# A change to a kernel

A Trainium2 kernel in raw Bass. Each change is traced through the code before it is run; then its result is given, and at the end why.

## The inputs

From the reference program:

~~~python
kernel_name = 'mk_adaln_d2_jaxref_r8_111f4b'
~~~

The reference program's inputs, by name, type and shape:

~~~text
L0_attn_x: float32 [8, 512, 128]
L0_attn_w_qkv: float32 [128, 384]
L0_attn_b_qkv: float32 [384]
L0_attn_w_proj: float32 [128, 128]
L0_attn_b_proj: float32 [128]
L0_ffn_W1: float32 [8, 256, 128]
L0_ffn_b1: float32 [8, 256]
L0_ffn_W2: float32 [8, 128, 256]
L0_ffn_b2: float32 [8, 128]
L0_ffn_Wg: float32 [8, 128]
L0_ffn_bg: float32 [8]
L0_c: float32 [8, 128]
L0_wmod: float32 [128, 768]
L1_attn_Wq: float32 [128, 768]
L1_attn_Wk: float32 [128, 768]
L1_attn_Wv: float32 [128, 1536]
L1_attn_Wg: float32 [128, 1536]
L1_attn_Wo: float32 [1536, 128]
L1_attn_conv_q: float32 [768, 4]
L1_attn_conv_k: float32 [768, 4]
L1_attn_conv_v: float32 [1536, 4]
L1_attn_Wgk: float32 [128, 12]
L1_attn_Wb: float32 [128, 12]
L1_attn_b_b: float32 [12]
L1_attn_A_log: float32 [12]
L1_attn_dt_bias: float32 [12]
L1_attn_g_norm_weight: float32 [128]
L1_ffn_router_w: float32 [128, 8]
L1_ffn_w1: float32 [128, 512]
L1_ffn_b1: float32 [512]
L1_ffn_w2: float32 [512, 128]
L1_ffn_b2: float32 [128]
L1_c: float32 [8, 128]
L1_wmod: float32 [128, 768]
~~~

## The kernel

This version passes the check below. Parts that the changes do not touch are left out, as marked.

~~~python
from contextlib import ExitStack
import concourse.bass as bass
from concourse import mybir
F32 = mybir.dt.float32
BF16 = mybir.dt.bfloat16
U32 = mybir.dt.uint32
ALU = mybir.AluOpType
ACT = mybir.ActivationFunctionType
AX = mybir.AxisListType
P = 128
MASKED = -1.0e30
ENTER, LEAVE = (0, 3), 4
# ... lines 13 to 24 stand in the diff
    "bm_ready": 6, "dt_scaled": 6, "pt_scaled": 12, "b_out": 512, "b_in": 64, "t_ready": 4, "t_out": 64, "t_in": 512, "x_zero": 1, "lv_ps": 64, "lv_16": 24,
    "lv_sb": 40, "ks_ps": 9, "r_ready": 9, "qs_ps": 12, "qse_ready": 9, "yd_ps": 12, "dl_ready": 12, "pd_ps": 12,
    "o_ready": 12, "su_ps": 6, "sd_ready": 2, "s_ready": 6, "gt_ps": 12, "gate_ready": 12, "osq_ready": 6,
    "ot_ready": 4, "of_ready": 4, "on_ready": 3, "og_ready": 3, "og_ps": 12, "ogt_ready": 12, "wo_ps": 4,
    "wo_done": 4, "rt_ps": 1, "rt_d": 1, "rt_e": 1, "rt_ready": 1, "f_ps": 4, "f_sb": 4, "f2_ps": 1,
}
def at(b, signal, k, ahead=0):
    n = IN_ROW[signal.name]
    if isinstance(b, tuple):
        pair, i = b
        return pair * (2 * n) + ((i + ahead) * n + k)
    return b * n + ahead * n + k
# ... lines 37 to 41 left out
def adaln_two_layers(nc, L0_attn_x, L0_attn_w_qkv, L0_attn_b_qkv, L0_attn_w_proj, L0_attn_b_proj, L0_ffn_W1, L0_ffn_b1,
# ... lines 43 to 46 left out
    NB, T, D = L0_attn_x.shape
    NT = T // P
# ... lines 49 to 52 left out
    NE, HID = L0_ffn_W1.shape[:2]
    HT = HID // P
# ... lines 55 to 59 left out
    HS = [slice(0, 8, 2), slice(1, 8, 2), slice(8, 12)]
# ... lines 61 to 70 left out
    with ExitStack() as ctx:
        def sb(name, shape, dt=F32):
            return ctx.enter_context(nc.sbuf_tensor(name, shape, dt))
        def dram(name, shape, dt=F32):
            return nc.dram_tensor(name, shape, dt).ap()
        banks = ctx.enter_context(nc.psum_tensor("bank", [P, 8 * 512], F32))
        PS = [banks[:, 512 * i:512 * (i + 1)] for i in range(8)]
# ... lines 78 to 89 left out
        iota8 = sb("iota8", [P, NE])
# ... lines 91 to 93 left out
        wqkv = sb("wqkv", [P, 3 * D])
        wproj = sb("wproj", [P, D])
        wo = sb("wo", [P, HD, D])
        wgate = sb("wgate", [P, HD * DV])
        w1 = sb("w1", [P, FT * P])
        w2 = sb("w2", [P, FT, D])
        wgb = sb("wgb", [P, 2 * HD])
        router0 = sb("router0", [P, NE])
        router1 = sb("router1", [P, NE])
        conv = sb("conv", [P, NCV, 4])
        bqk = sb("bqk", [P, 2])
        bv = sb("bv", [P, D])
# ... lines 106 to 109 left out
        b1e = sb("b1e", [P, NE * HT])
        b2e = sb("b2e", [NE, D])
        b1f = sb("b1f", [P, FT])
        bproj = sb("bproj", [P, D])
        b2f = sb("b2f", [P, D])
        bgate = sb("bgate", [P, NE])
        gated = sb("gated", [P, 2, D])
        wproj_g = sb("wproj_g", [P, D])
        b2e_g = sb("b2e_g", [NE, D])
        mod_t = sb("mod_t", [P, 8, NB + 1])
        mod_b = sb("mod_b", [P, 8])
        mod_0 = sb("mod_0", [P, 2])
        xin = sb("xin", [P, NT, D])
        xs = sb("xs", [P, NT, D])
        xn = sb("xn", [P, NT, D])
        h_pad = sb("h_pad", [P, 8 + T])
# ... lines 126 to 131 stand in the diff
        vq = sb("vq", [P, NQK * T + NT * HD * DV])
        qk_t = vq[:, 0:NQK * T].rearrange("p (n t) -> p n t", t=T)
        v_all = vq[:, NQK * T:].rearrange("p (c h v) -> p c h v", c=NT, h=HD)
        half = HA * T // 2
        q_stack = vq[:, 0:half].bitcast(BF16).rearrange("p (h t) -> p h t", h=HA)
        k_stack = vq[:, half:2 * half].bitcast(BF16).rearrange("p (h t) -> p h t", h=HA)
        v32 = vq[:, 2 * half:2 * half + NT * HA * 32].rearrange("p (c h d) -> p c h d", c=NT, h=HA)
        o = 2 * half + NT * HA * 32
# ... lines 140 to 193 left out
        w1t = arena[:, 8 * HW:8 * HW + NE * HT * P].rearrange("p (n m) -> p n m", m=P)
        w2t = arena[:, 8 * HW + NE * HT * P:8 * HW + 2 * NE * HT * P].rearrange("p (n m) -> p n m", m=P)
        o = 8 * HW + 2 * NE * HT * P
        hid = arena[:, o:o + 2 * HT * T].rearrange("p (i j t) -> p i j t", i=2, j=HT)
        o += 2 * HT * T
# ... lines 199 to 214 left out
        comb = sb("comb", [P, NT, NE])
        comb_t = arena[0:NE, o:o + T]
# ... lines 217 to 221 left out
        w1_bounce = dram("w1_bounce", [P, NE * HT * P])
        w2_bounce = dram("w2_bounce", [P, NE * HT * P])
        wv_rows = dram("wv_rows", [P, 2, HD * DV])
        gate_rows = dram("gate_rows", [NB, 4 * D])
# ... lines 226 to 235 left out
        xin_free, x_done, out_sent = sig("xin_free"), sig("x_done"), sig("out_sent")
        ln_var, ln_rstd, ln_xn, ln_ps, h_ready = [sig(n) for n in ("ln_var", "ln_rstd", "ln_xn", "ln_ps", "h_ready")]
        dve_step, act_step = sig("dve_step"), sig("act_step")
# ... lines 239 to 245 left out
        st_ps, p_ready, pv_ps, y_sb, yt_ps, y_norm, y2_ps, y2_sb, proj_ps = [sig(n) for n in (
            "st_ps", "p_ready", "pv_ps", "y_sb", "yt_ps", "y_norm", "y2_ps", "y2_sb", "proj_ps")]
        lg_ps, top_d, top_e, comb_ready, ct_ps, ct_sb, b2_ps, hid_ps, hid_sb, moe_ps, moe_acc = [sig(n) for n in (
            "lg_ps", "top_d", "top_e", "comb_ready", "ct_ps", "ct_sb", "b2_ps", "hid_ps", "hid_sb", "moe_ps", "moe_acc")]
        gb_ps, gb_z, gb_e, gk_ready = [sig(n) for n in ("gb_ps", "gb_z", "gb_e", "gk_ready")]
        z_ps, tap0, taps, taps_added, qkv_t, vt_ps, v_tok, vd_ps, vd_ready = [sig(n) for n in (
            "z_ps", "tap0", "taps", "taps_added", "qkv_t", "vt_ps", "v_tok", "vd_ps", "vd_ready")]
# ... lines 253 to 264 left out
        gt_ps, gate_ready, osq_ready, ot_ready, of_ready, on_ready, og_ready, og_ps, ogt_ready, wo_ps, wo_done = [
            sig(n) for n in ("gt_ps", "gate_ready", "osq_ready", "ot_ready", "of_ready", "on_ready", "og_ready", "og_ps",
                             "ogt_ready", "wo_ps", "wo_done")]
# ... lines 268 to 272 left out
        y2_bank, proj_bank = PS[4], PS[5]
        max_banks, y_bank, yt_bank = [PS[0], PS[7]], PS[5], PS[7]
        HALF = [(t, range(h, h + n)) for t, n in enumerate((8, 4, 2, 2)) for h in range(0, HG, n)]
# ... lines 276 to 280 left out
            t, hs = UNITS[u]
            a, z = unit_banks(u)
            per_bank = len(hs) // 2
            pair = banks[:, 512 * a:512 * z].rearrange("p (i w) -> p i w", i=2)
            return pair[:, :, 0:per_bank * (t + 1) * P].rearrange("p i (h w) -> p i h w", h=per_bank)
        def score_t_bank(h, i):
            return PS[(3, 4, 6)[i] if h >= HG and h % 2 == 0 else i]
        logit_bank, comb_bank, b2_bank = PS[1], PS[0], PS[1]
        rt_bank = PS[0]
        def hid_bank(n):
            return PS[2 + n % 4]
        def moe_bank(e):
            return PS[6 + e % 2]
        gb_bank = PS[1]
        LEAD_TILES = NQK + 3
        def z_slot(n):
            return n if n < LEAD_TILES else n + 1
        def z_bank(n):
            return PS[2 + z_slot(n) % 3]
        def vd_slot(c):
            return [None, LEAD_TILES, NCT + 1, NCT + 2][c]
        def vd_bank(c):
            return PS[2 + vd_slot(c) % 3] if c else PS[6]
# ... lines 304 to 369 left out
        const_loads = [
# ... lines 371 to 382 left out
            (b1e[:, :].rearrange("p (e j) -> p e j", j=HT), L0_ffn_b1.rearrange("e (j p) -> p e j", p=P)),
# ... lines 384 to 388 left out
        w1raw = arena[:, 0:NE * HT * P].rearrange("p (n m) -> p n m", m=P)
        w2raw = arena[:, NE * HT * P:2 * NE * HT * P].rearrange("p (n m) -> p n m", m=P)
        wmod = arena[:, 2 * NE * HT * P:2 * NE * HT * P + 12 * D].rearrange("p (l j d) -> p l j d", l=2, j=6)
# ... lines 392 to 398 left out
        const_loads += [
            (tap_rows, L1_attn_conv_v[(HD - VD) * DV:HD * DV, :].rearrange("n k -> (n k)").partition_broadcast(P)),
            (wv_raw[:, 0, :], L1_attn_Wv),
            (w1raw.rearrange("p (e j) d -> p e j d", j=HT), L0_ffn_W1.rearrange("e (j p) d -> p e j d", p=P)),
            (w2raw.rearrange("p (e j) m -> p e j m", j=HT), L0_ffn_W2.rearrange("e o (j m) -> o e j m", m=P)),
        ]
        first_loads = [
            (c_t[:, 0, :], L0_c.rearrange("b d -> d b")), (c_t[:, 1, :], L1_c.rearrange("b d -> d b")),
            (wmod[:, 0], L0_wmod.rearrange("p (j d) -> p j d", j=6)), (wmod[:, 1], L1_wmod.rearrange("p (j d) -> p j d", j=6)),
            (wqkv[:, :], L0_attn_w_qkv), (bqk[:, :], L0_attn_b_qkv[0:2 * D].rearrange("(s m) -> m s", s=2)),
            (bv[:, :], L0_attn_b_qkv[2 * D:3 * D].partition_broadcast(P)),
        ]
        FIRST_LOADS, CONSTS = 16 * len(first_loads), 16 * len(const_loads)
        NW = NE * HT
# ... lines 413 to 415 left out
        def _(pe):
# ... lines 417 to 420 left out
            for i, (l, j) in enumerate([(l, j) for l in range(2) for j in (0, 1, 3, 4)]):
                mm(PS[0][:, i * NB:(i + 1) * NB], wmod[:, l, j, :], c_t[:, l, :], start=True, stop=True)
            for l in range(2):
                last = mm(PS[1][0:NB, l * 2 * D:(l + 1) * 2 * D].rearrange("b (j d) -> b j d", j=2), c_t[:, l, :],
# ... lines 425 to 429 left out
            def transpose_norm(b, k):
                for t in range(NT):
                    if t % 2 == 0:
                        pe.wait_ge(ln_xn, at(b, ln_xn, 2 * k + t // 2 + 1))
                    last = tr(ln_banks(k)[t // 2][:, t * P:(t + 1) * P], xn[:, t, :], ident[:, :])
                    if t % 2:
                        last.then_inc(ln_ps, 1)
            def enter_norm(b, ahead):
                transpose_norm(b, ENTER[ahead])
            def enter_qkv(b, ahead):
                pe.wait_ge(h_ready, at(b, h_ready, 2 * ENTER[ahead] + 2))
                if ahead:
                    pe.wait_ge(gate_ready, at(b, gate_ready, NG * (NT - 1)))
                for i in range(2):
                    mm(qk_banks[i][:, :], wqkv[:, i * D:(i + 1) * D], h_0, start=True, stop=True).then_inc(qk_ps, 1)
                for t in range(NT):
                    last = mm(v_bank[:, t * D:(t + 1) * D], h_0[:, t * P:(t + 1) * P], wqkv[:, 2 * D:3 * D], start=True, stop=True)
# ... lines 447 to 485 left out
            with pe.Fori(0, NB // 2) as pair:
                for i_row in range(2):
                    b = (pair, i_row)
                    lowers = [0]
                    def layer_norm(k):
                        bank, n = {1: (7, 19), 2: (5, 18), LEAVE: (7, 2)}[k]
# ... lines 492 to 494 left out
                        pe.wait_ge(h_ready, at(b, h_ready, 2 * k + 2))
# ... lines 496 to 498 left out
                    def scores_t(h):
                        if h % HG == 0:
                            pe.wait_ge(m_in[h // HG], at(b, m_in[h // HG], 16))
                        for i, lot in enumerate(([0], [1], [2, 3])):
                            ps, c0 = score_t_bank(h, i), 0
                            if h > HG:
                                pe.wait_ge(p_ready, at(b, p_ready, 3 * (h - 2) + i + 1))
                            elif h == HG:
                                pe.wait_ge(s_max, at(b, s_max, 2 * NU))
                            elif h:
                                pe.wait_ge(p_ready, at(b, p_ready, 3 * (h - 1) + i + 1))
# ... lines 510 to 517 left out
                    def weigh(g):
                        if g:
                            pe.wait_ge(y_sb, at(b, y_sb, g))
# ... lines 521 to 524 left out
                        for j in range(NT):
                            if j < 3:
                                pe.wait_ge(p_ready, at(b, p_ready, 12 * g + 10 + j))
# ... lines 528 to 532 left out
                        last.then_inc(pv_ps, 1)
                    def turn(g):
                        pe.wait_ge(y_sb, at(b, y_sb, g + 1))
                        if g:
                            pe.wait_ge(y_norm, at(b, y_norm, g))
# ... lines 538 to 541 left out
                        last.then_inc(yt_ps, 1)
# ... lines 543 to 567 left out
                    turn(3)
                    ps = y2_bank
                    pe.wait_ge(y_norm, at(b, y_norm, 4))
                    for t in range(NT):
                        last = tr(ps[:, t * P:(t + 1) * P], y_tok[:, t, :], ident[:, :])
                    last.then_inc(y2_ps, 1)
                    pe.wait_ge(y2_sb, at(b, y2_sb, 1))
                    pe.wait_ge(wp_gated, at(b, wp_gated, 1))
# ... lines 576 to 582 stand in the diff
                        last = mm(ps[:, t * NE:(t + 1) * NE], h_t[:, t * P:(t + 1) * P], router0[:, :], start=True, stop=True)
                    last.then_inc(lg_ps, 1)
                    pe.wait_ge(w_in, at(b, w_in, 32))
                    def expert_in(e):
                        for j in range(HT):
                            n = e * HT + j
                            ps = hid_bank(n)
                            if n >= 4:
                                pe.wait_ge(hid_sb, at(b, hid_sb, n - 3))
                            mm(ps[:, :], w1t[:, n, :], h_t[:, :], start=True, stop=True).then_inc(hid_ps, 1)
                    def expert_out(e):
                        pe.wait_ge(hid_sb, at(b, hid_sb, HT * (e + 1)))
                        ps = moe_bank(e)
                        if e >= 2:
                            pe.wait_ge(moe_acc, at(b, moe_acc, e - 1))
                        for t in range(NT):
# ... lines 599 to 605 stand in the diff
                    ps = comb_bank
                    for t in range(NT):
                        last = tr(ps[0:NE, t * P:(t + 1) * P], comb[:, t, :], ident[:, :])
                    last.then_inc(ct_ps, 1)
                    pe.wait_ge(w2_gated, at(b, w2_gated, 1))
                    expert_out(0)
                    pe.wait_ge(ct_sb, at(b, ct_sb, 1))
                    ps = b2_bank
                    for t in range(NT):
                        last = mm(ps[:, t * D:(t + 1) * D], comb_t[0:NE, t * P:(t + 1) * P], b2e_g[:, :], start=True, stop=True)
                    last.then_inc(b2_ps, 1)
                    for e in range(1, NE):
                        if e + 1 < NE:
# ... lines 619 to 624 left out
                    last.then_inc(gb_ps, 1)
# ... lines 626 to 636 left out
                    def decays():
                        pe.wait_ge(gk_ready, at(b, gk_ready, 1))
                        steps_of = gk[:, :, :].rearrange("p c h -> p (c h)")
                        for k, mask in enumerate((upto, later, ones)):
# ... lines 641 to 643 left out
                    def slot_free(m):
                        if m == LEAD_TILES + 3:
                            pe.wait_ge(vd_ready, at(b, vd_ready, 2))
                        elif m >= 3:
                            before = m - 3 if m - 3 < LEAD_TILES else m - 4
                            pe.wait_ge(taps, at(b, taps, before + 1))
                    def tile(n):
                        slot_free(z_slot(n))
                        mm(z_bank(n)[:, :], wconv[:, n * P:(n + 1) * P], h_t[:, :], start=True, stop=True).then_inc(z_ps, 1)
# ... lines 653 to 672 left out
                    def to_rows(c, first, done, banks):
                        for i, lot in enumerate((range(0, 4), range(4, NP))):
# ... lines 675 to 707 left out
                    def key_row(g, j):
                        h = range(HD)[HS[g]][j]
                        return h, slice(DK * (h % 2), DK * (h % 2) + DK)
                    def key_products(c, banks, with_first, done, ready):
                        sl = slice(c * P, (c + 1) * P)
                        for n, (g, j) in enumerate(BY_ROWS):
# ... lines 714 to 737 left out
                    def levels(c):
# ... lines 739 to 749 left out
                        for s in range(8):
# ... lines 751 to 762 left out
                            for g in range(NL):
# ... lines 764 to 776 left out
                                for j in range(LH):
# ... lines 778 to 785 left out
                                    for q in (0, DK) if s != 4 else (0,):
                                        r = slice(q, q + DK)
                                        up, low = slice(q, q + 32), slice(q + 32, q + DK)
# ... lines 789 to 809 left out
                    def gate_proj(c):
# ... lines 811 to 814 left out
                        else:
# ... lines 816 to 818 left out
                            pe.wait_ge(wo_done, at(b, wo_done, 2))
# ... lines 820 to 822 left out
                    def state_products(c, first, done, banks):
                        sl = slice(c * P, (c + 1) * P)
                        for n, (g, j) in enumerate(BY_ROWS):
# ... lines 826 to 833 left out
                    def key_part(c):
                        pe.wait_ge(s_ready, at(b, s_ready, 2 * c))
                        if c + 1 == NT:
                            pe.wait_ge(h_ready, at(b, h_ready, 2 * ENTER[1] + 2))
# ... lines 838 to 848 left out
                    def unknowns(c):
                        if c == 2:
                            pe.wait_ge(wo_done, at(b, wo_done, 1))
# ... lines 852 to 856 left out
                        for g in range(NG):
# ... lines 858 to 862 left out
                            for j, h in enumerate(range(HD)[HS[g]]):
# ... lines 864 to 866 left out
                    def outputs(c):
                        if c + 1 < NT:
                            pe.wait_ge(kd_ready, at(b, kd_ready, c + 1))
                            for i, lot in enumerate((range(0, 4), range(4, NP))):
# ... lines 871 to 883 left out
                        for g in range(NG):
# ... lines 885 to 889 left out
                            for j, h in enumerate(range(HD)[HS[g]]):
# ... lines 891 to 904 left out
                    def project(c, lot=range(HD)):
# ... lines 906 to 908 left out
                        for h in lot:
                            last = mm(ps[:, 0:D], ogt[:, h, :], wo[:, h, :], start=(h == 0), stop=(h == HD - 1))
# ... lines 911 to 921 left out
                    pe.wait_ge(wo_done, at(b, wo_done, NT - 1))
                    scores(b, 1, 0)
                    scores(b, 1, 1)
                    layer_norm(LEAVE)
                    ps = rt_bank
                    for t in range(NT):
                        last = mm(ps[:, t * NE:(t + 1) * NE], h_t[:, t * P:(t + 1) * P], router1[:, :], start=True, stop=True)
# ... lines 929 to 937 left out
                    for t in range(NT):
                        for j in range(FT):
                            last = mm(ps[:, t * D:(t + 1) * D], hid1[:, j, t * P:(t + 1) * P], w2[:, j, :], start=(j == 0), stop=(j == FT - 1))
# ... lines 941 to 947 left out
        def _(dve):
# ... lines 949 to 959 left out
            V.memset(u32[:, :, :], 0.0).then_inc(xin_free, 1)
# ... lines 961 to 965 left out
            then(V.tensor_scalar(mod4[:, :, 1, 0:NB], ps4[:, :, 1, :], 1.0, None, ALU.add))
            V.tensor_copy(mod_t[:, :, NB:NB + 1], mod_t[:, :, 0:1])
            then(V.tensor_copy(g_tmp, PS[1][0:NB, :]))
            def make_gates():
# ... lines 970 to 972 left out
                V.scalar_tensor_tensor(g_rows, g_tmp, -1.0, g_rows, ALU.add, ALU.mult).then_inc(gates_made, 1)
# ... lines 974 to 982 left out
                then(V.tensor_scalar(wo[:, :, :], wo[:, :, :], gnorm[:, 0:1], None, ALU.mult))
            row, steps = [0], [0]
            def step():
                steps[0] += 1
                return at(row[0], dve_step, steps[0])
            def statistics(b, k, src):
                for t in range(NT):
# ... lines 990 to 995 stand in the diff
                dve.wait_ge(dve_step, step())
                V.tensor_scalar(mv[:, 0, :], mv[:, 0, :], 0.5, None, ALU.mult)
                V.scalar_tensor_tensor(mv[:, 1, :], mv[:, 1, :], D / 4.0, mv[:, 1, :], ALU.mult, ALU.mult).then_inc(dve_step, 1)
                dve.wait_ge(dve_step, step())
                V.tensor_tensor(mv[:, 1, :], mv[:, 1, :], mv[:, 2, :], ALU.add).then_inc(ln_var, 1)
            def normalise(b, k, src):
                dve.wait_ge(ln_rstd, at(b, ln_rstd, k + 1))
                for t in range(NT):
                    last = V.tensor_scalar(xn[:, t, :], src[:, t, :], mv[:, 0, t:t + 1], rstd[:, t:t + 1], ALU.subtract, ALU.mult)
                    if t % 2:
                        last.then_inc(ln_xn, 1)
            def modulate(b, k, dst, mod):
                for i in range(2):
                    half = slice(T // 2 * i, T // 2 * (i + 1))
                    dve.wait_ge(ln_ps, at(b, ln_ps, 2 * k + i + 1))
                    V.tensor_scalar(dst[:, half], ln_banks(k)[i][:, half], mod[:, 1:2], mod[:, 0:1], ALU.mult, ALU.add).then_inc(h_ready, 1)
            def enter_stats(b, ahead):
# ... lines 1013 to 1016 left out
                statistics(b, ENTER[ahead], xin)
            def enter_norm(b, ahead):
                normalise(b, ENTER[ahead], xin)
            def enter_h(b, ahead):
                modulate(b, ENTER[ahead], h_0, mod_0[:, :])
            def enter_qkv(b, ahead):
                dve.wait_ge(v_ps, at(b, v_ps, 1, ahead))
                V.tensor_tensor(v32[:, :, :, 0:DA], v_bank[:, :].rearrange("p (c h d) -> p c h d", c=NT, h=HA),
                                bv[:, :].rearrange("p (h d) -> p h d", h=HA).unsqueeze(1).to_broadcast([P, NT, HA, DA]), ALU.add).then_inc(v_ready, 1)
# ... lines 1026 to 1046 left out
            turn_weights()
            for u in range(NU):
                row_max(0, 0, u)
            split_maxima(0, 0, 0)
            with dve.Fori(0, NB // 2) as pair:
                for i_row in range(2):
                    b = (pair, i_row)
                    row[0] = (pair, 0)
# ... lines 1055 to 1061 stand in the diff
                        return ps[:, :].rearrange("p (c d) -> p c d", c=NT)
                    for u in range(NU, 2 * NU):
                        row_max(b, 0, u)
                    split_maxima(b, 0, 1)
                    for g in range(4):
                        dve.wait_ge(yt_ps, at(b, yt_ps, g + 1))
                        ps = yt_bank[:, :].rearrange("p (c h d) -> p c h d", c=NT, d=32)
                        V.reciprocal(rec[:, :, :], ps[:, :, :, DA]).then_inc(dve_step, 1)
# ... lines 1070 to 1081 stand in the diff
                    pos = small[:, 64:96].rearrange("p (c e) -> p c e", c=NT)
                    diff, wt, com2 = small[:, 96:100], small[:, 100:108].rearrange("p (i c) -> p i c", i=2), small[:, 128:160].rearrange("p (c e) -> p c e", c=NT)
                    dve.wait_ge(lg_ps, at(b, lg_ps, 1))
                    raw = logit_bank[:, 0:NT * NE].rearrange("p (c e) -> p c e", c=NT)
                    V.tensor_tensor(logits, raw, bgate[:, :].unsqueeze(1).to_broadcast([P, NT, NE]), ALU.add).then_inc(dve_step, 1)
                    dve.wait_ge(dve_step, step())
                    dve.sem_inc(lg_go, 1)
                    for t in range(NT):
# ... lines 1090 to 1100 left out
                    V.tensor_scalar(diff, ex, 1.0, None, ALU.add).then_inc(dve_step, 1)
# ... lines 1102 to 1106 left out
                    for t in range(NT):
                        V.tensor_scalar(comb[:, t, :], iota8[:, :], pos[:, t, 0:1], wt[:, 0, t:t + 1], ALU.is_equal, ALU.mult)
                        last = V.tensor_scalar(com2[:, t, :], iota8[:, :], pos[:, t, 1:2], wt[:, 1, t:t + 1], ALU.is_equal, ALU.mult)
                    last.then_inc(dve_step, 1)
                    dve.wait_ge(dve_step, step())
                    V.tensor_tensor(comb[:, :, :], comb[:, :, :], com2, ALU.add).then_inc(comb_ready, 1)
                    dve.wait_ge(comb_ready, at(b, comb_ready, 1))
                    dve.wait_ge(b2_ps, at(b, b2_ps, 1))
# ... lines 1115 to 1128 stand in the diff
                    def over_tiles(row):
                        return row[:, :].unsqueeze(1).to_broadcast([P, NT, HD])
                    def scratch(i):
                        return small[:, 192 + i * 48:240 + i * 48].rearrange("p (c h) -> p c h", c=NT)
                    z, az, zb, ln1 = scratch(0), scratch(1), scratch(2), scratch(3)
                    V.tensor_tensor(zb, ps[:, :, 1, :], over_tiles(beta_bias), ALU.add)
                    V.tensor_tensor(z, ps[:, :, 0, :], over_tiles(dt_bias), ALU.add).then_inc(dve_step, 1)
                    dve.wait_ge(dve_step, step())
                    V.scalar_tensor_tensor(az, z, -1.0, z, ALU.mult, ALU.min).then_inc(gb_z, 1)
                    dve.wait_ge(gb_e, at(b, gb_e, 1))
                    V.scalar_tensor_tensor(z, z, 0.0, ln1, ALU.max, ALU.add).then_inc(dve_step, 1)
                    dve.wait_ge(dve_step, step())
                    V.tensor_tensor(gk[:, :, :], z, over_tiles(neg_a), ALU.mult)
                    V.tensor_scalar(zb, zb, 1.0, None, ALU.add).then_inc(dve_step, 1)
                    dve.wait_ge(dve_step, step())
                    V.reciprocal(beta[:, :, :], zb).then_inc(gk_ready, 1)
                    def convolve(i):
                        for n in lots(tap_stops)[i]:
                            dve.wait_ge(tap0, at(b, tap0, n + 1))
                            ps, a = z_bank(n), acc[:, n % 4, :]
                            for k in (2, 3):
                                ins = V.scalar_tensor_tensor(a[:, k:T], ps[:, 0:T - k], conv[:, n, 3 - k:4 - k], a[:, k:T], ALU.mult, ALU.add)
# ... lines 1151 to 1153 left out
                            ins.then_inc(taps, 1)
# ... lines 1155 to 1168 left out
                    def gram(c):
                        for g, hs in enumerate(HS):
# ... lines 1171 to 1179 left out
                    def attend(c):
                        for g, hs in enumerate(HS):
                            dve.wait_ge(qk2_ps, at(b, qk2_ps, NG * c + g + 1))
                            V.tensor_tensor(pt[:, c % 2, hs, :], qk2_banks(c)[g][:, :].rearrange("p (h t) -> p h t", h=GH), dt[:, hs, :], ALU.mult).then_inc(pt_ready, 1)
                    def subst(c):
# ... lines 1185 to 1195 left out
                        for i in range(1, HB):
# ... lines 1197 to 1200 left out
                            V.tensor_reduce(x[:, :, i, 0:i], tmp, AX.X, ALU.add, negate=True).then_inc(dve_step, 1)
# ... lines 1202 to 1207 left out
                        V.tensor_reduce(blk_u[:, :].rearrange("p (i c) -> p i c", c=HB), tmp, AX.X, ALU.add).then_inc(dve_step, 1)
# ... lines 1209 to 1213 left out
                        V.tensor_reduce(rows[:, HB:BS, 0:HB], tmp, AX.X, ALU.add, negate=True).then_inc(dve_step, 1)
                        dve.wait_ge(dve_step, step())
                        V.tensor_copy(blk_x[:, :].rearrange("p (c k) -> p c k", k=BS), cols).then_inc(t_ready, 1)
                    def levels(c):
                        dve.wait_ge(t_in, at(b, t_in, 16 * NBK * (c + 1)))
                        for s in range(3):
                            for g in range(NL):
                                hs = slice(LH * g, LH * (g + 1))
                                dve.wait_ge(lv_ps, at(b, lv_ps, L_PS * c + NL * s + g + 1))
                                ps = level_bank(s, g)[:, 0:LH * DK].rearrange("p (h t) -> p h t", h=LH)
                                if s == 0:
                                    if c == 0 and g == 0:
                                        dve.wait_ge(z_ps, at(b, z_ps, NCT))
# ... lines 1227 to 1237 left out
                    def differences(c):
                        dve.wait_ge(v_scaled, at(b, v_scaled, c + 1))
                        for g in range(NG):
                            dve.wait_ge(ks_ps, at(b, ks_ps, NG * (c - 1) + g + 1))
                            ps = ks_banks[g]
                            for j, h in enumerate(range(HD)[HS[g]]):
                                ins = V.scalar_tensor_tensor(rb[:, h, :], ps[:, j * P:(j + 1) * P], neg_dec[:, c, h:h + 1], v_all[:, c, h, :], ALU.mult, ALU.add)
                            ins.then_inc(r_ready, 1)
                    def outputs(c):
                        if c + 1 < NT:
                            if c:
                                dve.wait_ge(sd_ready, at(b, sd_ready, c))
                            for i in range(2):
# ... lines 1251 to 1253 left out
                                ns = slice(4 * i, min(4 * i + 4, NP))
# ... lines 1255 to 1258 left out
                                V.tensor_tensor(state[:, ns, :], su_banks[i][:, 0:n * DV].rearrange("p (n v) -> p n v", n=n), sdec[:, ns, :], ALU.add).then_inc(s_ready, 1)
                        for g, hs in enumerate(HS):
# ... lines 1261 to 1267 left out
                            V.tensor_tensor(ob[:, hs, :], low_banks[g][:, :].rearrange("p (h t) -> p h t", h=GH), qse[:, hs, :], ALU.add).then_inc(o_ready, 1)
# ... lines 1269 to 1280 left out
                    def square(c):
                        for g, hs in enumerate(HS):
# ... lines 1283 to 1295 left out
                            for h in range(GH * g, GH * (g + 1)):
                                last = V.scalar_tensor_tensor(og[:, h, :], ob[:, h, :], fac[:, 1, h:h + 1], gate(c)[:, h, :], ALU.mult, ALU.mult)
                            if c + 1 == NT:
                                last.then_inc(on_ready, 1)
                        if c + 1 < NT:
                            last.then_inc(og_ready, 1)
                    def project(c):
                        dve.wait_ge(wo_ps, at(b, wo_ps, c + 1))
# ... lines 1304 to 1309 stand in the diff
                            "project": project}
                    walk["square"] = square
                    for stage in (enter_stats, enter_norm, enter_h, enter_qkv):
                        walk[stage.__name__] = lambda ahead, stage=stage: stage(b, ahead)
# ... lines 1314 to 1320 stand in the diff
                    tot, r1 = small[:, 96:100], small[:, 100:104]
                    p2 = small[:, 104:112].rearrange("p (c i) -> p c i", c=NT)
                    row_max(b, 1, 0)
                    row_max(b, 1, 1)
                    dve.wait_ge(rt_ps, at(b, rt_ps, 1))
                    logits = rt_bank[:, 0:NT * NE].rearrange("p (c e) -> p c e", c=NT)
                    V.reduce_max(tot, logits, AX.X).then_inc(dve_step, 1)
                    dve.wait_ge(dve_step, step())
                    V.tensor_tensor(ex, logits, wide(tot, [P, NT, NE]), ALU.subtract).then_inc(rt_d, 1)
# ... lines 1330 to 1339 left out
                    V.tensor_tensor(tot, p2[:, :, 0], p2[:, :, 1], ALU.add).then_inc(dve_step, 1)
# ... lines 1341 to 1345 left out
                    V.tensor_tensor(tot, p2[:, :, 0], p2[:, :, 1], ALU.add).then_inc(rt_ready, 1)
                    dve.wait_ge(rt_ready, at(b, rt_ready, 1))
                    dve.wait_ge(b2_gated, at(b, b2_gated, 1))
                    for t in range(NT):
                        last = V.scalar_tensor_tensor(xs[:, t, :], gated[:, 1, :], tot[:, t:t + 1], xs[:, t, :], ALU.mult, ALU.add)
# ... lines 1351 to 1356 left out
                    for t in range(NT):
                        last = V.scalar_tensor_tensor(xn[:, t, :], f2_bank[:, t * D:(t + 1) * D], tot[:, t:t + 1], gates[:, 3, :], ALU.mult, ALU.mult)
                    last.then_inc(dve_step, 1)
                    dve.wait_ge(dve_step, step())
                    V.tensor_tensor(xs[:, :, :], xs[:, :, :], xn[:, :, :], ALU.add).then_inc(x_done, 1)
        @block.scalar
        def _(act):
# ... lines 1364 to 1376 left out
            def step():
                steps[0] += 1
                return at(row[0], act_step, steps[0])
            def deviation(b, k):
                act.wait_ge(ln_var, at(b, ln_var, k + 1))
                A.activation(lnv[:, :], mv[:, 1, :], ACT.Ln, scale=1.0 / D, bias=eps5[:, 0:1]).then_inc(act_step, 1)
                act.wait_ge(act_step, step())
                A.activation(rstd[:, :], lnv[:, :], ACT.Exp, scale=-0.5).then_inc(ln_rstd, 1)
# ... lines 1385 to 1405 left out
            with act.Fori(0, NB // 2) as pair:
                for i_row in range(2):
# ... lines 1408 to 1412 left out
                    def copy_y(g):
                        act.wait_ge(pv_ps, at(b, pv_ps, g + 1))
                        A.copy(y32[:, g, :], y_bank[:, :]).then_inc(y_sb, 1)
                    for h in range(HA):
                        if h >= 8 and h % 4 == 0:
                            act.wait_ge(pv_ps, at(b, pv_ps, h // 4 - 1))
                        c0 = 0
                        for i, n in enumerate((T, T - P, T - 2 * P + P)):
                            act.wait_ge(st_ps, at(b, st_ps, 3 * h + i + 1))
                            A.activation(p_t[h // 4 % 2][:, h % 4, c0:c0 + n], score_t_bank(h, i)[:, 0:n], ACT.Exp, scale=SA).then_inc(p_ready, 1)
# ... lines 1423 to 1428 left out
                    act.wait_ge(y2_ps, at(b, y2_ps, 1))
                    A.copy(y_t, y2_bank[:, :]).then_inc(y2_sb, 1)
                    layer_norm(1)
                    act.wait_ge(top_d, at(b, top_d, 1))
                    A.activation(small[:, 108:112], small[:, 96:100], ACT.Exp).then_inc(top_e, 1)
                    for n in range(NE * HT):
                        if n == 2 * HT:
                            act.wait_ge(ct_ps, at(b, ct_ps, 1))
# ... lines 1437 to 1443 stand in the diff
                    act.wait_ge(gb_z, at(b, gb_z, 1))
                    A.activation(zb, zb, ACT.Exp, scale=-1.0)
                    A.activation(az, az, ACT.Exp).then_inc(act_step, 1)
                    act.wait_ge(act_step, step())
                    A.activation(ln1, az, ACT.Ln, bias=ones[:, 0:1]).then_inc(gb_e, 1)
                    def first_tap(n):
                        act.wait_ge(z_ps, at(b, z_ps, n + 1))
                        if n >= 4:
                            act.wait_ge(qkv_t, at(b, qkv_t, n - 3))
                        A.activation(acc[:, n % 4, :], z_bank(n)[:, :], ACT.Identity, scale=conv[:, n, 3:4])
                        A.activation(second(n)[:, 0:T - 1], z_bank(n)[:, 0:T - 1], ACT.Identity, scale=conv[:, n, 2:3]).then_inc(tap0, 1)
                    def silu(n):
                        act.wait_ge(taps_added, at(b, taps_added, n + 1))
# ... lines 1457 to 1473 left out
                    def load_inverses():
                        act.wait_ge(t_out, at(b, t_out, 16))
                        for q in range(NBK // 2, NBK):
                            r, d = slice(BS * q, BS * (q + 1)), slice(BS * q % DK, BS * q % DK + BS)
# ... lines 1478 to 1508 left out
                    def keys(c):
                        if c and c + 1 < NT:
                            act.wait_ge(kd_ready, at(b, kd_ready, c))
                        for i, n in enumerate((512, 256)):
# ... lines 1513 to 1517 left out
                    def queries(c):
                        for i, n in enumerate((512, 256)):
                            act.wait_ge(qt_ps, at(b, qt_ps, 2 * c + i + 1))
                            A.activation(squares(c)[1][:, 512 * i:512 * i + n], q_banks(c)[i][:, 0:n], ACT.Square).then_inc(q_sq, 1)
                    def key_scale(c):
                        act.wait_ge(k_ss, at(b, k_ss, c + 1))
                        A.activation(ssq[:, c, HD:2 * HD], ssq[:, c, HD:2 * HD], ACT.Ln, bias=eps6[:, 0:1]).then_inc(act_step, 1)
                        act.wait_ge(act_step, step())
                        A.activation(rn[:, c, HD:2 * HD], ssq[:, c, HD:2 * HD], ACT.Exp, scale=0.5).then_inc(act_step, 1)
                        act.wait_ge(act_step, step())
                        A.activation(ssq[:, c, HD:2 * HD], ssq[:, c, HD:2 * HD], ACT.Exp, scale=-1.0).then_inc(k_norm, 1)
                    def query_scale(c):
                        act.wait_ge(q_ss, at(b, q_ss, c + 1))
                        A.activation(ssq[:, c, 0:HD], ssq[:, c, 0:HD], ACT.Ln, bias=eps6[:, 0:1]).then_inc(act_step, 1)
                        act.wait_ge(act_step, step())
# ... lines 1533 to 1539 left out
                    def levels(c):
                        lower = [(slice(32, 64), slice(0, 32)), (slice(96, P), slice(64, 96))]
                        for s in range(3, 8):
                            if s == 6 and c + 1 == NT:
                                enter_stats(b, 1)
                            for g in range(NL):
                                hs = slice(LH * g, LH * (g + 1))
# ... lines 1547 to 1572 left out
                    def query_part(c):
                        for g in range(NG):
                            act.wait_ge(qs_ps, at(b, qs_ps, NG * c + g + 1))
                            ps = low_banks[g]
                            for j, h in enumerate(range(HD)[HS[g]]):
# ... lines 1578 to 1583 left out
                    def square(c):
                        for g, hs in enumerate(HS):
                            act.wait_ge(o_ready, at(b, o_ready, NG * c + g + 1))
                            A.activation(osq[:, hs, :], ob[:, hs, :], ACT.Square).then_inc(osq_ready, 1)
                    def rms(c):
                        act.wait_ge(ot_ready, at(b, ot_ready, c + 1))
                        A.activation(fac[:, 0, :], fac[:, 0, :], ACT.Ln, scale=1.0 / DV, bias=eps5[:, 0:1]).then_inc(act_step, 1)
                        act.wait_ge(act_step, step())
# ... lines 1592 to 1603 left out
                    layer_norm(LEAVE)
# ... lines 1605 to 1612 left out
                    act.dma_start(out[bass.ds(this, 1), :, :].rearrange("a (c p) d -> p (a c) d", p=P), xs[:, :, :]).then_inc(out_sent, 16)
            act.wait_ge(out_sent, 16 * (NB + 1))
        @block.gpsimd
        def _(pool):
# ... lines 1617 to 1647 left out
            G.iota(iota8[:, :], pattern=[[1, NE]], base=0, channel_multiplier=0, allow_small_or_imprecise_dtypes=True)
# ... lines 1649 to 1686 left out
            with pool.Fori(0, NB) as b:
# ... lines 1688 to 1690 left out
                G.tensor_tensor(b2e_g[:, :], b2e[:, :], gates[0:NE, 1, :], ALU.mult)
                G.tensor_tensor(wproj_g[:, :], wproj[:, :], gates[:, 0, :], ALU.mult).then_inc(wp_gated, 1)
                pool.wait_ge(bp_gated, at(b, bp_gated, 1))
                pool.wait_ge(ln_xn, at(b, ln_xn, 2))
                G.tensor_tensor(xin[:, :, :], xin[:, :, :], gated[:, 0, :].unsqueeze(1).to_broadcast([P, NT, D]), ALU.add).then_inc(x_biased, 1)
                pool.wait_ge(w_in, at(b, w_in, 32))
                G.tensor_tensor(w2t, w2t, gates[:, 1, :].unsqueeze(1).to_broadcast([P, NE * HT, D]), ALU.mult).then_inc(w2_gated, 1)
                def convolve(i):
                    for n in lots(add_stops)[i]:
                        pool.wait_ge(taps, at(b, taps, n + 1))
                        G.tensor_tensor(acc[:, n % 4, 1:T], acc[:, n % 4, 1:T], second(n)[:, 0:T - 1], ALU.add).then_inc(taps_added, 1)
                def mask(c):
                    if c == 0:
                        pool.wait_ge(gk_ready, at(b, gk_ready, 1))
# ... lines 1705 to 1707 left out
                def scale_decays(c):
                    pool.wait_ge(beta_ready, at(b, beta_ready, c + 1))
                    for g in range(NG):
                        hs = slice(GH * g, GH * (g + 1))
                        pool.wait_ge(dt_ready, at(b, dt_ready, NG * c + g + 1))
                        G.tensor_tensor(dt[:, hs, :], dt[:, hs, :], wide(beta[:, c, hs], [P, GH, P]), ALU.mult).then_inc(dt_scaled, 1)
                def gram(c):
                    for g, hs in enumerate(HS):
# ... lines 1716 to 1760 left out
        def _(sp):
            def tokens(b, ahead):
                sp.wait_ge(xin_free, at(b, xin_free, 1, ahead))
                sp.dma_start(xin[:, :, :], L0_attn_x[bass.ds((b + ahead) % NB, 1), :, :].rearrange("a (c p) d -> p (a c) d", p=P)).then_inc(x_in, 16)
            def enter_parts(b, ahead):
                of_q = stack_rows[0][0:KS].rearrange("(n r d) h t -> n r h d t", n=PARTS, r=PARTS)
                of_k = stack_rows[1][0:KS].rearrange("(r n d) h t -> n r h d t", n=PARTS, r=PARTS)
                for i, rows in enumerate((of_q, of_k)):
# ... lines 1769 to 1775 left out
                for i in range(2):
                    for stack, source, out in zip((q_stack, k_stack), stack_rows, parts_out):
                        if i == 0:
                            sp.wait_ge(out, at(b, out, IN_ROW[out.name], ahead))
                        hs = slice(8 * i, 8 * i + 8)
# ... lines 1781 to 1786 left out
            for dst, src in first_loads[0:4]:
                sp.dma_start(dst, src).then_inc(first_in, 16)
            tokens(0, 0)
            for dst, src in first_loads[4:]:
                sp.dma_start(dst, src).then_inc(first_in, 16)
            for dst, src in const_loads:
                sp.dma_start(dst, src).then_inc(consts_in, 16)
# ... lines 1794 to 1800 left out
            with sp.Fori(0, NB) as b:
# ... lines 1802 to 1814 left out
                for c in range(NT):
# ... lines 1816 to 1819 left out
                    for q in range(NBK):
                        r = slice(BS * q, BS * (q + 1))
# ... lines 1822 to 1827 left out
                    for q in range(NBK if c else NBK // 2):
                        r, d = slice(BS * q, BS * (q + 1)), slice(BS * q % DK, BS * q % DK + BS)
# ... lines 1830 to 1858 left out
~~~

## The check

Each version is built for the chip and then run in the instruction-level simulator with its race detector on. The run must end, and the outputs must be finite and agree with the reference within bounds. A version can fail by a data race, a semaphore race, a deadlock, NaN or inf, wrong values, a read of memory that it has not written, or a refusal by the build. The simulator fills memory that was never written with NaN and refuses most reads of bytes that still belong to an earlier tile. The race detector takes semaphore waits and drains, with what follows from them, as order. Queue order serves between TensorE's matmuls and transposes, except in the row-tile case below; on another engine it does not order a compute instruction's write after an earlier compute instruction's read, whatever the distance. It also counts as data races, when nothing orders them, two engines on one PSUM bank and 32-partition quadrant, reads included; two matmuls from different row tiles of one tiling mode into one bank and quadrant; and two Pool instructions in which different Q7 cores both read or both write the same 16 partitions, the cores being counted from each operand's start partition. A wait on an engine's compute instruction covers its earlier compute instructions. Most reads of SBUF or PSUM bytes last written under another tensor's name are refused, padding included.

## Change 1, to the kernel above

~~~diff
--- before.py
+++ after.py
@@ -13,12 +13,12 @@
 EXP_LN = "natural_log_exp_and_others"
 IN_ROW = {
     "x_in": 16, "b2_gated": 1, "bp_gated": 1, "wp_gated": 1, "w2_gated": 1, "x_biased": 1, "w_in": 32, "wc_in": 64, "gates_in": 16, "v_pads": 1, "xin_free": 1, "x_done": 1, "out_sent": 16,
-    "ln_var": 4, "ln_rstd": 4, "ln_xn": 8, "ln_ps": 8, "h_ready": 8, "dve_step": 164, "act_step": 21, "pool_step": 0,
+    "ln_var": 4, "ln_rstd": 4, "ln_xn": 8, "ln_ps": 8, "h_ready": 8, "dve_step": 168, "act_step": 21, "pool_step": 0,
     "qk_ps": 2, "qk_f": 2, "qk_parts": 6, "rest_made": 4, "v_ps": 1, "v_ready": 1, "parts_out_q": 144, "parts_out_k": 144, "stacks_in_low": 32, "stacks_in_high": 32, "s_ps": 22,
     "s_max": 22, "m_parts": 2, "m_ps": 2, "m_sb": 2, "m_out": 32, "m_in_0": 16, "m_in_1": 16, "st_ps": 48,
-    "p_ready": 48, "pv_ps": 4, "y_sb": 4, "yt_ps": 4, "y_norm": 4, "y2_ps": 1, "y2_sb": 1, "proj_ps": 1, "lg_ps": 1,
+    "p_ready": 48, "pv_ps": 4, "y_sb": 4, "yt_ps": 4, "y_norm": 4, "y2_ps": 1, "y2_sb": 1, "proj_ps": 2, "lg_ps": 1,
     "top_d": 1, "top_e": 1, "comb_ready": 1, "ct_ps": 1, "ct_sb": 1, "b2_ps": 1, "hid_ps": 16, "hid_sb": 16,
-    "moe_ps": 8, "moe_acc": 8, "gb_ps": 1, "gb_z": 1, "gb_e": 1, "gk_ready": 1, "z_ps": 20, "tap0": 20, "taps": 20, "taps_added": 20,
+    "moe_ps": 32, "moe_acc": 8, "gb_ps": 1, "gb_z": 1, "gb_e": 1, "gk_ready": 1, "z_ps": 20, "tap0": 20, "taps": 20, "taps_added": 20,
     "qkv_t": 20, "vt_ps": 8, "v_tok": 8, "vd_ps": 4, "vd_ready": 4, "gm_ready": 4, "small_ps": 1, "kt_ps": 8, "qt_ps": 8, "dec_ready": 1,
     "k_sq": 8, "q_sq": 8, "k_ss": 4, "q_ss": 4, "k_norm": 4, "q_norm": 4, "beta_ready": 4, "v_scaled": 4, "kd_ready": 3, "lower_ps": 14, "l_ps": 12,
     "dt_ready": 12, "g_ps": 12, "gd_ready": 12, "qk2_ps": 12, "pt_ready": 12,
@@ -126,6 +126,7 @@
         h_t = h_pad[:, 8:8 + T]
         gates = sb("gates", [P, 4, D])
         st = sb("st", [P, NT, 6])
+        st_out = sb("st_out", [P, NT, 6])
         mv = sb("mv", [P, 3, NT])
         rstd = sb("rstd", [P, NT])
         small = sb("small", [P, 512])
@@ -576,7 +577,8 @@
                     ps = proj_bank
                     for t in range(NT):
                         last = mm(ps[:, t * D:(t + 1) * D], y_t[:, t * P:(t + 1) * P], wproj_g[:, :], start=True, stop=True)
-                    last.then_inc(proj_ps, 1)
+                        if t % 2:
+                            last.then_inc(proj_ps, 1)
                     layer_norm(1)
                     ps = logit_bank
                     for t in range(NT):
@@ -599,7 +601,7 @@
                             for j in range(HT):
                                 last = mm(ps[:, t * D:(t + 1) * D], hid[:, e % 2, j, t * P:(t + 1) * P], w2t[:, e * HT + j, :],
                                           start=(j == 0), stop=(j == HT - 1))
-                        last.then_inc(moe_ps, 1)
+                            last.then_inc(moe_ps, 1)
                     expert_in(0)
                     expert_in(1)
                     pe.wait_ge(comb_ready, at(b, comb_ready, 1))
@@ -990,6 +992,8 @@
                     last = V.bn_stats(st[:, t, :], src[:, t, :])
                 last.then_inc(dve_step, 1)
                 dve.wait_ge(dve_step, step())
+                moments(st)
+            def moments(st):
                 V.tensor_tensor(mv[:, 0, :], st[:, :, 1], st[:, :, 4], ALU.add)
                 V.tensor_tensor(mv[:, 2, :], st[:, :, 2], st[:, :, 5], ALU.add)
                 V.tensor_tensor(mv[:, 1, :], st[:, :, 1], st[:, :, 4], ALU.subtract).then_inc(dve_step, 1)
@@ -1055,7 +1059,7 @@
                     V.tensor_copy(mod_b[:, :], mod_t[:, :, bass.ds(row_of(b), 1)].rearrange("p n a -> p (n a)")).then_inc(dve_step, 1)
                     dve.wait_ge(dve_step, step())
                     def layer_norm(k, src):
-                        statistics(b, k, src)
+                        moments(st_out if k == LEAVE else st)
                         normalise(b, k, src)
                         modulate(b, k, h_t[:, :], mod_b[:, 2 * min(k, 3):2 * min(k, 3) + 2])
                     def tiles(ps):
@@ -1070,12 +1074,22 @@
                         dve.wait_ge(dve_step, step())
                         V.tensor_tensor(y_tok[:, :, 32 * g:32 * (g + 1)].rearrange("p c (h d) -> p c h d", d=DA), ps[:, :, :, 0:DA],
                                         wide(rec[:, :, :], [P, NT, 4, DA]), ALU.mult).then_inc(y_norm, 1)
-                    dve.wait_ge(proj_ps, at(b, proj_ps, 1))
                     dve.wait_ge(gates_in, at(b, gates_in, 16))
                     dve.wait_ge(out_sent, at(b, out_sent, 16))
                     dve.wait_ge(x_biased, at(b, x_biased, 1))
-                    V.tensor_tensor(xs[:, :, :], tiles(proj_bank), xin[:, :, :], ALU.add).then_inc(xin_free, 1)
-                    dve.wait_ge(xin_free, at(b, xin_free, 2))
+                    for i, ts in enumerate((slice(0, 2), slice(2, NT))):
+                        dve.wait_ge(proj_ps, at(b, proj_ps, i + 1))
+                        add = V.tensor_tensor(xs[:, ts, :], tiles(proj_bank)[:, ts, :], xin[:, ts, :], ALU.add)
+                        if i == 0:
+                            add.then_inc(dve_step, 1)
+                            dve.wait_ge(dve_step, step())
+                        else:
+                            add.then_inc(xin_free, 1)
+                            dve.wait_ge(xin_free, at(b, xin_free, 2))
+                        for t in range(NT)[ts]:
+                            last = V.bn_stats(st[:, t, :], xs[:, t, :])
+                    last.then_inc(dve_step, 1)
+                    dve.wait_ge(dve_step, step())
                     layer_norm(1, xs)
                     logits = small[:, 0:NT * NE].rearrange("p (c e) -> p c e", c=NT)
                     top = small[:, 32:64].rearrange("p (c e) -> p c e", c=NT)
@@ -1115,14 +1129,21 @@
                     V.tensor_tensor(xs[:, :, :], tiles(b2_bank), xs[:, :, :], ALU.add).then_inc(dve_step, 1)
                     dve.wait_ge(dve_step, step())
                     for e in range(NE):
-                        dve.wait_ge(moe_ps, at(b, moe_ps, e + 1))
                         if e:
                             dve.wait_ge(moe_acc, at(b, moe_acc, e))
                         for t in range(NT):
+                            dve.wait_ge(moe_ps, at(b, moe_ps, NT * e + t + 1))
                             last = V.scalar_tensor_tensor(xs[:, t, :], moe_bank(e)[:, t * D:(t + 1) * D], comb[:, t, e:e + 1],
                                                           xs[:, t, :], ALU.mult, ALU.add)
+                            if e + 1 == NE and t + 1 < NT:
+                                last.then_inc(dve_step, 1)
+                            if e + 1 == NE and t:
+                                dve.wait_ge(dve_step, step())
+                                V.bn_stats(st[:, t - 1, :], xs[:, t - 1, :])
                         last.then_inc(moe_acc, 1)
                     dve.wait_ge(moe_acc, at(b, moe_acc, NE))
+                    V.bn_stats(st[:, NT - 1, :], xs[:, NT - 1, :]).then_inc(dve_step, 1)
+                    dve.wait_ge(dve_step, step())
                     layer_norm(2, xs)
                     dve.wait_ge(gb_ps, at(b, gb_ps, 1))
                     ps = gb_bank[:, 0:NT * 2 * HD].rearrange("p (c k h) -> p c k h", c=NT, k=2)
@@ -1304,6 +1325,11 @@
                         V.tensor_tensor(wide_x(c), wo_bank(c)[:, 0:D], gates[:, 2, :], ALU.mult).then_inc(dve_step, 1)
                         dve.wait_ge(dve_step, step())
                         V.tensor_tensor(xs[:, c, :], xs[:, c, :], wide_x(c), ALU.add).then_inc(wo_done, 1)
+                        dve.wait_ge(wo_done, at(b, wo_done, c + 1))
+                        last = V.bn_stats(st_out[:, c, :], xs[:, c, :])
+                        if c + 1 == NT:
+                            last.then_inc(dve_step, 1)
+                            dve.wait_ge(dve_step, step())
                     def wide_x(c):
                         return xn[:, c, :]
                     walk = {"conv": convolve, "keys": keys, "queries": queries, "key_scale": key_scale, "gram": gram, "attend": attend, "subst": subst, "levels": levels, "differences": differences, "outputs": outputs, "rms": rms, "scale": scale,
@@ -1314,7 +1340,6 @@
                     for name, c in dve_stages:
                         if name in walk and (name, c) != ("rms", NT - 1):
                             walk[name](c)
-                    dve.wait_ge(wo_done, at(b, wo_done, NT))
                     layer_norm(LEAVE, xs)
                     top = small[:, 32:64].rearrange("p (c e) -> p c e", c=NT)
                     ex = small[:, 64:96].rearrange("p (c e) -> p c e", c=NT)
@@ -1437,7 +1462,7 @@
                             A.copy(comb_t[:, :], comb_bank[0:NE, :]).then_inc(ct_sb, 1)
                         act.wait_ge(hid_ps, at(b, hid_ps, n + 1))
                         if n >= 2 * HT and n % HT == 0:
-                            act.wait_ge(moe_ps, at(b, moe_ps, n // HT - 1))
+                            act.wait_ge(moe_ps, at(b, moe_ps, NT * (n // HT - 1)))
                         A.activation(hid[:, n // HT % 2, n % HT, :], hid_bank(n)[:, :], ACT.Relu, bias=b1e[:, n:n + 1]).then_inc(hid_sb, 1)
                     layer_norm(2)
                     az, zb, ln1 = [small[:, 192 + i * 48:240 + i * 48] for i in (1, 2, 3)]
~~~

### Trace

1. The hunks in order.
   - `IN_ROW`: "dve_step" 164 to 168, "proj_ps" 1 to 2, "moe_ps" 8 to 32.
   - A new SBUF tensor `st_out` [P, NT, 6] F32, 96 bytes per partition with NT = 4.
   - PE projection: `proj_ps` is now raised after t = 1 and t = 3, on `proj_bank` = PS[5].
   - PE `expert_out`: `moe_ps` is raised once per token tile, on PS[6 + e % 2].
   - DVE `statistics` is split, with `moments(st)` taken out of it.
   - DVE `layer_norm` calls `moments` only, on `st_out` for LEAVE and on `st` otherwise.
   - DVE residual: two half adds out of PS[5], each followed by `bn_stats` into `st`.
   - DVE experts: a `moe_ps` wait per tile; `bn_stats` is interleaved for e = 7.
   - DVE `project`: `bn_stats` into `st_out[:, c, :]`.
   - The wait on `wo_done` NT before `layer_norm(LEAVE, xs)` goes.
   - ACT: its `moe_ps` wait is multiplied by NT.

2. Does the `dve_step` total still match? `statistics` used three increments: one after `bn_stats` and two in the moments.
   - `layer_norm(1)`: the half add gives 1, the last `bn_stats` 1, the moments 2. That is 4 against 3.
   - `layer_norm(2)`: e = 7 with t = 0, 1, 2 gives 3, the final `bn_stats` 1, the moments 2. That is 6 against 3.
   - LEAVE: `project` at c = 3 gives 1, the moments 2. That is 3 against 3.
   - The sum is 164 + 1 + 3 = 168. The constant agrees.

3. Do the waits in the last expert pair with the increments? Let S be the count before e = 7.
   - t = 0: the multiply-add raises to S+1, with no wait.
   - t = 1: it raises to S+2, then `step()` asks for S+1, and `bn_stats` reads tile 0.
   - t = 2: it raises to S+3, the wait is for S+2, and tile 1 is read.
   - t = 3: there is no `dve_step` increment, the wait is for S+3, and tile 2 is read. `last` is still the multiply-add, because the `bn_stats` result is not assigned, so `moe_acc` is raised by tile 3's accumulation.
   - Then `moe_acc` NE is awaited, `bn_stats` of tile 3 raises to S+4, and `step()` asks for S+4.
   Four increments meet four steps, all raised by one engine, so no step here hangs or reads `xs` early.

4. `moe_ps` counts: PE raises 4 per expert, 32 per row. DVE waits for 4e + t + 1, from 1 (e = 0, t = 0) to 32 (e = 7, t = 3). ACT at n = 4 (HT = 2, since `hid_ps` is 16 for NE = 8) waits for NT * 1 = 4, the end of expert 0, where it waited for 1 before. At n = 14 it waits for 24, the end of expert 5, whose `hid` half is reused by expert 7. These values carry the old meaning.

5. Residual add, semaphores first. PE runs
   `for t in range(NT): last = mm(ps[:, t * D:(t + 1) * D], ...)` with `if t % 2: last.then_inc(proj_ps, 1)`.
   With D = 128, t = 0 and 1 write columns 0 to 255 of PS[5] and raise `proj_ps` to 1. Then t = 2 and 3 write columns 256 to 511 and raise it to 2. DVE waits for 1 and issues `V.tensor_tensor(xs[:, ts, :], tiles(proj_bank)[:, ts, :], xin[:, ts, :], ALU.add)` with ts = 0:2.
   The data in columns 0 to 255 is complete by then, since matmuls complete in program order (the Trainium skill, "TensorE: Matmul & The Clock Gate").

6. Is the other half of the bank quiet while DVE reads? `banks` gives PS[5] as 512 fp32 columns, exactly one 2 KiB bank, and `proj_bank` is that single slice. The t = 2 matmul writes the same bank on all 128 partitions, hence all four quadrants.
   PE has no wait between t = 1 and t = 2: the loop holds only `mm` and the increment. DVE's wait for 1 covers matmuls 0 and 1 only.
   The Trainium skill, "PSUM — Partial Sum Buffer", says a TensorE write against a VectorE read on one bank and quadrant collides even at disjoint columns, and that the guard must be by bank and quadrant. The check counts the same pair as a data race.

7. Could another DVE wait order matmuls 2 and 3 before that read?
   - `gates_in` and `out_sent` are DMA signals for the gates and for the previous row's output.
   - `x_biased` is raised by Pool after `wp_gated`'s producer, `bp_gated`, `ln_xn` 2 and the add on `xin`. The printed Pool lines wait on nothing that PE raises after the projection starts.
   - `y_norm` and `yt_ps` come before the projection.
   No printed line makes DVE's first half add wait for `proj_ps` 2. In the other direction, PE does not wait for DVE before t = 2. The pair is unordered both ways.

8. The same question for the experts. For e = 0, `moe_bank(0)` is PS[6]. PE writes columns 0 to 127 for t = 0 (two matmuls, j = 0 and 1), raises `moe_ps` to 1, and goes on with t = 1 into columns 128 to 255 of the same PS[6].
   For e = 0, DVE's entry to this loop follows `b2_ps`, and PE issues that product after `expert_out(0)`. A wait on a PE instruction covers its earlier ones, so expert 0 closes.
   For e = 1, DVE waits for `moe_acc` 1 and `moe_ps` 5, then reads PS[7] columns 0 to 127. PE has meanwhile no wait between t = 0 and t = 1 of `expert_out(1)`. Its writes to columns 128 to 511 of PS[7] are not ordered with DVE's read. Before the change one `moe_ps` per expert stood after t = 3 and shut this out. The conflict recurs for e = 2 to 7.

9. By contrast, `transpose_norm` splits its halves over `ln_banks(k)[t // 2]`, so a half signal there is followed by writes to the other listed bank. Neither new split changes banks in the middle.

10. `st` and `st_out` contents.
   - `st[:, 0:4]` is filled by the two half loops for k = 1, and by tiles 0 to 3 for k = 2; both finish with a `dve_step` wait before `moments`.
   - `st_out[:, c, :]` is written for c = 0 to 3 in `project`, each behind `wo_done` c + 1, and the c = 3 one is awaited.
   - `enter_stats` for the next row uses `st`, so it cannot overwrite the saved LEAVE moments.
   - The removed `wo_done` NT wait is replaced by the one in `project(3)`.
   Every element has its writer first.

11. `xin_free` is now raised by the second half add only. The first half's read of `xin` is already awaited by its own `dve_step`, so the next token load cannot overtake it. Operands stay legal: one PSUM input per DVE instruction, and `bn_stats` reads SBUF `xs`.

12. Weighing. Counts, statistics buffers and residual data flow hold. The fault met first is step 6: PE writing columns 256 to 511 of PS[5] while DVE may read columns 0 to 255 on the same quadrants, in the first row. Step 8 repeats it on PS[7] and PS[6]. Both follow from missing order in the printed lines, whatever the timing. The forecast is a data race reported as a PSUM bank conflict, first at the projection.

Verdict before the run: it fails with a data race (chance of passing: 3 in 100).

### Result

The version failed with a data race.

~~~text
PsumBankConflict: PSUM bank conflict (core 0): DVE READ(bank) and the earlier PE WRITE(bank) both use PSUM bank 5, partitions 0-31, and nothing orders them: the earlier instruction is PE instruction #366 and engine DVE is only synchronized with PE instructions through #364.
Prior Instruction I-674 :  PE Matmult out=[dt.float32@bank_set+2944:[[4096, 128], [1, 128]]] in=[dt.float32@wproj_g_set:[[128, 128], [1, 128]], dt.float32@arena_set+6528:[[21504, 128], [1, 128]]] start_tensor_calc=True stop_tensor_calc=True tile_size=(128, 128) tile_position=(0, 0)  update:S[proj_ps]++1
Current Instruction I-5542 : DVE TensorTensor wait:S[proj_ps]>=R[DVE_tmp_5539] out=[dt.float32@xs_set:[[512, 128], [1, 256]]] in=[dt.float32@bank_set+2560:[[4096, 128], [1, 256]], dt.float32@xin_set:[[512, 128], [1, 256]]] op=AluOpType.add  update:S[dve_step]++1
~~~

## Trying a fix

Step 6 found it: bank+2944 is t = 3, column 384 of PS[5]; DVE is synchronized only through #364, not that matmul, #366. Step 8 finds the same in PS[6] and PS[7]. DVE must wait for each bank's last signal; early waits cannot order later writes.

~~~diff
--- before.py
+++ after.py
@@ -1078,6 +1078,6 @@
                     dve.wait_ge(out_sent, at(b, out_sent, 16))
                     dve.wait_ge(x_biased, at(b, x_biased, 1))
+                    dve.wait_ge(proj_ps, at(b, proj_ps, 2))
                     for i, ts in enumerate((slice(0, 2), slice(2, NT))):
-                        dve.wait_ge(proj_ps, at(b, proj_ps, i + 1))
                         add = V.tensor_tensor(xs[:, ts, :], tiles(proj_bank)[:, ts, :], xin[:, ts, :], ALU.add)
                         if i == 0:
@@ -1130,8 +1130,8 @@
                     dve.wait_ge(dve_step, step())
                     for e in range(NE):
+                        dve.wait_ge(moe_ps, at(b, moe_ps, NT * (e + 1)))
                         if e:
                             dve.wait_ge(moe_acc, at(b, moe_acc, e))
                         for t in range(NT):
-                            dve.wait_ge(moe_ps, at(b, moe_ps, NT * e + t + 1))
                             last = V.scalar_tensor_tensor(xs[:, t, :], moe_bank(e)[:, t * D:(t + 1) * D], comb[:, t, e:e + 1],
                                                           xs[:, t, :], ALU.mult, ALU.add)
~~~

`proj_ps` 2 follows all writes to PS[5], and `moe_ps` NT * (e + 1) follows all of expert e, so no matmul of that bank is open when DVE reads. PE needs only `moe_acc` e - 1 before expert e, so the later waits make no cycle. Increments and row totals stay, as do the split adds and interleaved `bn_stats`. What remains is a fault hidden later, likely in `st_out` or the left-out order of `dve_stages`; that risk looks small. Chance of passing: 89 in 100.

The patched version passed the check.

The pass confirms that the later waits close the projection race and that nothing else fails the check; the patched version was not run on a chip. No run tested the expert hunk alone. The patch cures the fault. It gives up any overlap of the DVE reads with later matmuls in the same bank; the mid-bank increments stay and are still counted, but every printed wait on `proj_ps` or `moe_ps` is now for the count at the last matmul of the projection or of an expert. "PE needs only `moe_acc` e - 1" is false: `pe.wait_ge(hid_sb, at(b, hid_sb, HT * (e + 1)))` stands there too. The patched run ended, so the conclusion that the later waits make no cycle stands.

## Why change 1 failed

PSUM is guarded by bank and quadrant, not by column: the check's text and the Trainium skill's PSUM page both say so. Before the change, one increment after the last matmul protected each bank.

A chip would be harmed whenever the two accesses overlap: the PSUM page gives `PSUM_COLLISION`, status 1004, and mostly wrong data for a colliding reader, even at disjoint columns. No chip run is shown.

The trace in hindsight. The forecast was right, and steps 5 and 6 decided it. Steps 2 and 4 recount correctly: `dve_step` 164 + 1 + 3 = 168, `moe_ps` 8 * 4 = 32, ACT waits 4 and 24. Step 7 rests partly on left-out Pool lines, and the failing run settles it. Step 9 rests on the left-out `ln_banks`. The failing run stopped before step 8's fault; the patched version closes it together with the first, so no run shows it by itself.

To carry over. When a completion signal is split so that a reader may start earlier, check that the producer's remaining matmuls leave that PSUM bank and quadrant, or that another wait orders them with the read, as `b2_ps` does for expert 0; disjoint columns of one bank and quadrant do not separate two engines.
